# A change to a kernel

A Trainium2 kernel in raw Bass for eight cores. Each change is traced through the code before it is run; then its result is given, and at the end why.

## The inputs

From the reference program:

~~~python
kernel_name = 'mk_prb_d1_jaxref_1024_c22093'
def setup_inputs(seed: int = 0):
    np.random.seed(seed)
    _w = jnp.asarray
    def _L0_attn_setup():
        import jax, jax.numpy as jnp
        import numpy as np
        BSZ, T, DM, N = (8, 4096, 1024, 64)
        LN_EPS = 1e-05
        key = jax.random.key(seed)
        ks = jax.random.split(key, 7)
        return {'x': jax.random.normal(ks[0], (BSZ, T, DM), jnp.float32), 'log_A': jax.random.normal(ks[1], (DM, N), jnp.float32) * 0.01 - 4.0, 'B_param': jax.random.normal(ks[2], (DM, N), jnp.float32) * 0.01, 'C_param': jax.random.normal(ks[3], (DM, N), jnp.float32) * 0.01, 'D_param': jnp.ones((DM,), jnp.float32), 'log_dt': jax.random.normal(ks[4], (DM,), jnp.float32) * 0.01 - 4.0, 'ln_gamma': jnp.ones((DM,), jnp.float32), 'ln_beta': jnp.zeros((DM,), jnp.float32), 'W_out': jax.random.normal(ks[5], (DM, DM), jnp.float32) / np.sqrt(DM).astype(np.float32), 'b_out': jnp.zeros((DM,), jnp.float32)}
    _L0_attn_in = _L0_attn_setup()
    def _L0_ffn_setup():
        import jax, jax.numpy as jnp
        import numpy as np
        EMB = 1024
        FF = 4 * EMB
        def _ternary(w):
            scale = jnp.maximum(jnp.mean(jnp.abs(w)), 1e-08)
            w_t = jnp.clip(jnp.round(w / scale), -1.0, 1.0)
            return w + jax.lax.stop_gradient(w_t - w)
        key = jax.random.key(seed)
        kx, k1, k2, kb1, kb2 = jax.random.split(key, 5)
        x = jax.random.normal(kx, (4, 2048, EMB), dtype=jnp.float32)
        lim1 = 1.0 / np.sqrt(EMB)
        lim2 = 1.0 / np.sqrt(FF)
        W1 = jax.random.uniform(k1, (FF, EMB), jnp.float32, -lim1, lim1)
        b1 = jax.random.uniform(kb1, (FF,), jnp.float32, -lim1, lim1)
        W2 = jax.random.uniform(k2, (EMB, FF), jnp.float32, -lim2, lim2)
        b2 = jax.random.uniform(kb2, (EMB,), jnp.float32, -lim2, lim2)
        return {'x': x, 'W1': W1, 'b1': b1, 'W2': W2, 'b2': b2}
    _L0_ffn_in = _L0_ffn_setup()
    _d = {
        "L0_attn_x": _L0_attn_in["x"],
        "L0_attn_log_A": _L0_attn_in["log_A"],
        "L0_attn_B_param": _L0_attn_in["B_param"],
        "L0_attn_C_param": _L0_attn_in["C_param"],
        "L0_attn_D_param": _L0_attn_in["D_param"],
        "L0_attn_log_dt": _L0_attn_in["log_dt"],
        "L0_attn_ln_gamma": _L0_attn_in["ln_gamma"],
        "L0_attn_ln_beta": _L0_attn_in["ln_beta"],
        "L0_attn_W_out": _L0_attn_in["W_out"],
        "L0_attn_b_out": _L0_attn_in["b_out"],
        "L0_ffn_W1": _L0_ffn_in["W1"],
        "L0_ffn_b1": _L0_ffn_in["b1"],
        "L0_ffn_W2": _L0_ffn_in["W2"],
        "L0_ffn_b2": _L0_ffn_in["b2"],
    }
    _x0 = _d["L0_attn_x"]
    _d["L0_attn_x"] = jax.random.normal(jax.random.fold_in(jax.random.key(seed), 1), (8, 2048, 1024), dtype=_x0.dtype)
    del _x0
    return _d
~~~

## The kernel

This version passes the check below. Parts that the changes do not touch are left out, as marked.

~~~python
import math
import numpy as np
from contextlib import ExitStack
import concourse.bass as bass
import concourse.mybir as mybir
from concourse.bass_utils import run_bass_kernel_spmd
F32 = mybir.dt.float32
BF16 = mybir.dt.bfloat16
FP8 = mybir.dt.float8e4
U8 = mybir.dt.uint8
U32 = mybir.dt.uint32
AF = mybir.ActivationFunctionType
ALU = mybir.AluOpType
AX = mybir.AxisListType
T, D, NS, L, M, FF = 2048, 1024, 64, 128, 16, 4096
NU = 4
KX = 5
NKX = KX + 1
PAIRS = [(k, j) for k in range(NKX) for j in range(k + 1)]
NR = len(PAIRS)
NV = NR + NKX + 1
RW = 64
LAM0 = math.exp(-8.0)
TSn = 2048.0
EPS = 1e-5
NB, BT, NF, NP = 4, 512, 32, 16
ONE8, MINUS8 = 56.0, 184.0
NRES = 7
W1_ORDER = [7, 8, 9, 0, 10, 11, 1, 12, 13, 2, 14, 3, 4, 15, 5, 6]
W1_RANK = {p: i for i, p in enumerate(W1_ORDER)}
STREAM_SLOT = {7: 2, 8: 1, 9: 0, 10: 2, 11: 1, 12: 0, 13: 1, 14: 0, 15: 0}
# ... lines 32 to 37 stand in the diff
    ii = np.arange(L, dtype=np.float64)
    dif = ii[None, :] - ii[:, None]
    mask = dif >= 0
    cP = np.zeros((128, (NU + 1) * 128), dtype=np.float64)
    for k in range(NU):
# ... lines 43 to 62 left out
    for hf in range(2):
# ... lines 64 to 69 left out
def build_nc():
    nc = bass.Bass("TRN2", target_bir_lowering=False)
    def din(name, shape):
        return nc.dram_tensor(name, shape, F32, kind="ExternalInput")
    x_in = din("x", [T, D])
# ... lines 75 to 81 stand in the diff
    b2 = din("b2", [D])
    cP_in = din("cP", [128, (NU + 1) * 128])
    cQ_in = din("cQ", [128, M * NR])
    cWE_in = din("cWE", [NV, M * 128])
    cC_in = din("cC", [128, 514])
    cID_in = din("cID", [128, 128])
    out_t = nc.dram_tensor("out", [T, D], F32, kind="ExternalOutput")
# ... lines 89 to 110 left out
    w2q8 = at("w2q8", NF * 1024, FP8, a_W2Q)
# ... lines 112 to 127 left out
    woT = at("woT", 8 * 1024, BF16, a_H1)
    gm = [at(f"gm{k}", D, BF16, a_H1 + 16384 + 2048 * k) for k in range(NU + 1)]
    VTs = [at(f"VTs{i}", 512, BF16, a_H1 + 26624 + 1024 * i) for i in range(2)]
    Va = [at(f"Va{i}", 8 * RW, BF16, a_H1 + 28672 + 1024 * i) for i in range(2)]
    S = at("S", 8 * NR, F32, a_H1 + 30720)
    mst = at("mst", 8 * NR, F32, a_H1 + 31392)
    cQs = [at(f"cQsb{i}", NR, BF16, a_H1 + 32064 + 64 * i) for i in range(2)]
    gx = [at(f"gx{i}", 1024, F32, a_H2 + 4096 * i) for i in range(4)]
    yws = [at(f"yws{i}", D, F32, a_H2 + 16384 + 4096 * i) for i in range(2)]
    PF = at("PF", (NU + 1) * 128, F32, a_H2 + 28672)
    wv = [at("wv0", M * 128, BF16, a_H2 + 24576), at("wv1", M * 128, BF16, a_R)]
    PP = [at(f"PP{i}", (NU + 1) * 128, BF16, a_R + 4096 + 1280 * i) for i in range(2)]
    cQ = at("cQs", M * NR, F32, a_R + 6656)
    lA = at("lA_s", 512, F32, a_W2Q)
    lB = at("lB_s", 512, F32, a_W2Q + 2048)
    lC = at("lC_s", 512, F32, a_W2Q + 4096)
    dte = at("dte", 512, F32, a_W2Q + 6144)
    lG = at("lG", 512, F32, a_W2Q + 8192)
    wgD = at("wgD", 512, F32, a_W2Q + 10240)
    wk = [at(f"wk{k}", 512, F32, a_W2Q + 12288 + 2048 * k) for k in range(NKX)]
    wg = [at(f"wg{k}", 512, F32, a_W2Q + 24576 + 2048 * k) for k in range(NU)]
# ... lines 149 to 151 left out
    xr = [at(f"xr{i}", D, F32, a_XT + 8192 * i) for i in range(2)]
# ... lines 153 to 155 left out
    osb = [at(f"osb{i}", D, F32, a_XT + 24576 + 4096 * i) for i in range(2)]
# ... lines 157 to 160 left out
    def small(name, cols, dt=F32):
        return at(name, cols, dt, place(cols * (2 if dt == BF16 else 4)))
    cst = small("cst", 4)
    bns = small("bns", M * 12)
    mv = small("mv", 2 * M)
# ... lines 166 to 173 left out
    par = small("pars", NF + 24)
    b1s = par[:, 0:NF]
    gam8, bet8, D8 = (par[:, NF + 8 * i:NF + 8 * i + 8] for i in range(3))
    ab1 = small("ab1", NP)
    ab2 = small("ab2", NP)
# ... lines 179 to 184 stand in the diff
    pX = nc.alloc_psum_tensor("pX", [128, 1024], F32)
    pQ = nc.alloc_psum_tensor("pQ", [128, 1024], F32)
    pY = nc.alloc_psum_tensor("pY", [128, 1024], F32)
    pW = nc.alloc_psum_tensor("pW", [128, 1024], F32)
    ptile = [pX, pQ, pY, pW]
    pA = [t_[:, hf * 512:(hf + 1) * 512] for t_ in ptile for hf in range(2)]
    xbank = [pX[:, 0:512].bitcast(BF16), pX[:, 512:1024].bitcast(BF16)]
    vbank = pQ[:, 512:1024].bitcast(BF16)
    st = ExitStack()
    def sem(name):
        return st.enter_context(nc.semaphore(name))
    def bc_row(t, off, n=128, width=D):
        return bass.AP(t, off, [[0, n], [1, width]])
    with st:
        d_rows = sem("d_rows")
        d_cC = sem("d_cC")
        d_abc = sem("d_abc")
        d_x = [sem(f"d_x{i}") for i in range(4)]
        d_xl = [sem(f"d_xl{i}") for i in range(4)]
# ... lines 204 to 210 stand in the diff
        d_g2 = [sem(f"d_g2_{i}") for i in range(4)]
        d_p2 = [sem(f"d_p2_{i}") for i in range(3)]
        d_yw = [sem(f"d_yw{i}") for i in range(2)]
        d_tot = sem("d_tot")
# ... lines 215 to 218 left out
        d_out = [sem(f"d_out{i}") for i in range(2)]
        s_cst = sem("s_cst")
        s_zero = sem("s_zero")
        s_row = sem("s_row")
        s_exp = sem("s_exp")
        s_gh = sem("s_gh")
        s_w = sem("s_w")
        s_wgD = sem("s_wgD")
        s_wg = sem("s_wg")
        s_bc = sem("s_bc")
        s_gm = sem("s_gm")
        s_mom = sem("s_mom")
        s_var = sem("s_var")
# ... lines 232 to 234 left out
        s_xn = sem("s_xn")
# ... lines 236 to 240 left out
        s_vm = sem("s_vm")
        s_vtr = sem("s_vtr")
        s_vt = sem("s_vt")
# ... lines 244 to 247 left out
        s_ab1 = sem("s_ab1")
# ... lines 249 to 256 left out
        s_mm2 = sem("s_mm2")
        s_ep = sem("s_ep")
        with nc.Block() as blk:
            @blk.sync
            def _(sy):
                sy.dma_start(rows[0:2, :], rows_in.ap()).then_inc(d_rows, 16)
                for dst, o in ((lA, 0), (lB, 512), (lC, 1024)):
# ... lines 264 to 274 stand in the diff
                    elif p < NRES:
                        if p == 3:
                            sy.wait_ge(s_mom, 1)
                        sy.dma_start(kr[p - 3][:, :], src).then_inc(d_kr[p - 3], 16)
                    else:
# ... lines 280 to 288 stand in the diff
                    elif n == 1:
                        sy.wait_ge(s_xn, 16)
                    elif n == 2:
                        sy.wait_ge(d_yw[0], 16 * 8)
                        sy.wait_ge(d_yw[1], 16 * 8)
                    elif n == 3:
                        sy.wait_ge(s_ssm, M)
                    else:
                        sy.wait_ge(s_q1, NRES + n - 4 + 1)
                    sy.dma_start(g2[n % 4][:, :],
                                 w1_in.ap()[NRES + n, :, :]).then_inc(d_g2[n % 4], 16)
                def load_w2_sum(i):
                    if i < 4:
                        sy.wait_ge(s_q1, 3 + i + 1)
                    else:
                        sy.wait_ge(s_ab2, i - 3)
                    sy.dma_start(kr[i % 4][:, :],
                                 w2_in.ap()[W2_ORDER[i], :, :]).then_inc(d_kr[i % 4], 16)
                def load_w2(n):
                    if n == 0:
                        sy.wait_ge(s_mm1, NF)
                    elif n == 1:
                        sy.wait_ge(s_ssm, M)
                    elif n == 2:
                        sy.wait_ge(s_mm1, 2 * NF)
# ... lines 314 to 328 stand in the diff
                sy.wait_ge(s_tot2, 1)
                sy.dma_start(scr_t.ap(), tot[:, 1:2]).then_inc(d_tot, 16)
                sy.wait_ge(d_tot, 16)
                sy.dma_start(tb[:, :], bc_row(scr_t, 0, 128, 128)).then_inc(d_tb, 16)
                for n in range(2, NP - 3):
                    load_w2(n)
                sy.wait_ge(s_mm1, 3 * NF)
                sy.dma_start(bo_bc[:, :], bc_row(bout, 0)).then_inc(d_bias, 16)
                sy.dma_start(b2_bc[:, :], bc_row(b2, 0)).then_inc(d_bias, 16)
                def load_xy(e):
                    sl = slice(e * 128, (e + 1) * 128)
                    if e >= 2:
                        sy.wait_ge(s_ep, e - 1)
                    else:
                        sy.wait_ge(s_q2, NP)
                    sy.dma_start(xr[e % 2][:, :], x_in.ap()[sl, :]).then_inc(d_xr[e % 2], 16)
# ... lines 345 to 358 stand in the diff
                gp.memset(wv[1][:, :], 0.0)
                gp.memset(Va[0][:, :], 0.0)
                gp.memset(Va[1][:, :], 0.0).then_inc(s_zero, 1)
                gp.dma_start(cID[:, :], cID_in.ap()).then_inc(d_cid, 16)
                gp.dma_start(par[:, :], par_in.ap()).then_inc(d_par, 16)
                gp.dma_start(cQ[:, :], cQ_in.ap()).then_inc(d_par, 16)
                gp.dma_start(PF[:, :], cP_in.ap()).then_inc(d_par, 16)
# ... lines 366 to 391 stand in the diff
                ac.wait_ge(s_row, 1)
                ac.activation(dte[:, :], pY[:, 0:512], AF.Exp)
                ac.wait_ge(d_abc, 48)
                ac.activation(lA[:, :], lA[:, :], AF.Exp).then_inc(s_exp, 1)
# ... lines 396 to 405 stand in the diff
                    ac.wait_ge(s_var, g + 1)
                    ac.activation(sd.ap().unsqueeze(2)[:, 2 * g:2 * g + 2, :],
                                  mv3[:, 2 * g:2 * g + 2, 1:2], AF.Sqrt,
                                  bias=cst[:, 2:3]).then_inc(s_sq1, 1)
                def sqrt2(g):
                    ac.wait_ge(s_rs, g + 1)
                    ac.activation(sd2[:, 2 * g:2 * g + 2], y2[:, 2 * g:2 * g + 2], AF.Sqrt,
                                  bias=cst[:, 2:3]).then_inc(s_sq2, 1)
                def normalise(c):
                    ac.wait_ge(s_rs, c // 2 + 1)
                    if c >= 4:
                        ac.wait_ge(s_Q, c - 3)
                    ac.activation(xn[c % 4][:, :], gx[c % 4][:, :], AF.Identity,
                                  bias=sb[:, c:c + 1],
                                  scale=rstd[:, c:c + 1]).then_inc(s_xn, 1)
                def xT_evict(c):
                    ac.wait_ge(s_T, c + 1)
                    ac.activation(xT[:, c * 1024:(c + 1) * 1024], xbank[c % 2],
                                  AF.Copy, bias=0.0, scale=1.0).then_inc(s_xTev, 1)
                def VT_evict(c):
                    ac.wait_ge(s_vtr, c + 1)
                    if c >= 2:
                        ac.wait_ge(s_ssm, c - 1)
                    ac.activation(VTs[c % 2][:, :], vbank[:, 0:512], AF.Copy,
                                  bias=0.0, scale=1.0).then_inc(s_vt, 1)
                def abs1(n):
                    p = W1_ORDER[n]
                    if p >= NRES:
                        sl = STREAM_SLOT[p]
                        ac.wait_ge(d_rw[sl], 16 * (STREAM_USE[p] + 1))
                        src = dst = rw[sl]
                    else:
                        if p < 3:
                            ac.wait_ge(d_res1[p], 16)
                            src = res1[p]
                        else:
                            ac.wait_ge(d_kr[p - 3], 16)
                            src = kr[p - 3]
                        ac.wait_ge(s_ab1, n)
                        dst = junk
                    ac.activation(dst[:, :], src[:, :], AF.Abs,
                                  accum_out=ab1[:, n:n + 1]).then_inc(s_ab1, 1)
                def yT_evict(i):
                    ac.wait_ge(s_ssm, i + 1)
                    if i >= 2:
                        ac.wait_ge(s_wout, i - 1)
                    ac.activation(yT[i % 2][:, :], pY[:, :], AF.Copy,
                                  bias=0.0, scale=1.0).then_inc(s_yTev, 1)
                def yW_evict(i):
                    ac.wait_ge(s_wout, i + 1)
                    if i >= 2:
                        ac.wait_ge(d_yw[i % 2], 16 * (i // 2))
                    ac.activation(yws[i % 2][:, :], pW[:, :], AF.Copy,
# ... lines 459 to 479 stand in the diff
                        xT_evict(c + 2)
                    if c + 1 < M:
                        VT_evict(c + 1)
                    if c + 3 < M:
# ... lines 484 to 492 stand in the diff
                        yW_evict(c - 1)
                yW_evict(M - 1)
                def gelu(b, f):
                    n = b * NF + f
                    ac.wait_ge(s_mm1, n + 1)
                    ac.activation(h[b][:, f * BT:(f + 1) * BT], pA[n % 8], AF.Gelu,
                                  bias=b1s[:, f:f + 1]).then_inc(s_gelu, 1)
                def abs2(i):
                    ac.wait_ge(d_kr[i % 4], 16 * (i // 4 + 2))
                    if i < 13:
                        dst = kr[i % 4]
                    else:
                        ac.wait_ge(s_ab2, i)
                        dst = junk
                    ac.activation(dst[:, :], kr[i % 4][:, :], AF.Abs,
                                  accum_out=ab2[:, i:i + 1]).then_inc(s_ab2, 1)
                done = 0
# ... lines 510 to 516 stand in the diff
            def _(dv):
                dv.memset(cst[:, 0:1], 0.0)
                dv.memset(cst[:, 1:2], 1.0)
                dv.memset(cst[:, 2:3], EPS)
                dv.memset(cst[:, 3:4], 0.0)
                dv.memset(onesf[:, :], 1.0)
                dv.memset(tot[:, :], 0.0).then_inc(s_cst, 1)
                mv3 = mv.ap().rearrange("p (c two) -> p c two", two=2)
                def stats(c):
                    if c < 4:
                        dv.wait_ge(d_x[c], 16)
                    else:
# ... lines 529 to 541 stand in the diff
                    dv.reciprocal(rstd[:, cs], sd[:, cs])
                    dv.drain()
                    dv.tensor_tensor(vt1.ap().unsqueeze(2)[:, cs, :], mv3[:, cs, 1:2],
                                     rstd.ap().unsqueeze(2)[:, cs, :], ALU.mult)
                    dv.scalar_tensor_tensor(sb.ap().unsqueeze(2)[:, cs, :], mv3[:, cs, 0:1], -1.0,
                                            rstd.ap().unsqueeze(2)[:, cs, :],
                                            ALU.mult, ALU.mult)
                    dv.drain()
                    dv.tensor_tensor(y2[:, cs], vt1[:, cs], rstd[:, cs],
                                     ALU.mult).then_inc(s_rs, 1)
                    dv.tensor_scalar(sa[:, cs], rstd[:, cs], 1.0, None, ALU.add)
                def finish_pair2(g):
                    cs = slice(2 * g, 2 * g + 2)
                    dv.wait_ge(s_sq2, g + 1)
                    dv.reciprocal(rstd2[:, cs], sd2[:, cs])
                    dv.drain()
                def power(k):
                    dv.tensor_tensor(wk[k][:, :], wk[k - 1][:, :], lG[:, :],
                                     ALU.mult).then_inc(s_w, 1)
                def times_gamma(k):
                    dv.tensor_tensor(wg[k][:, :], wk[k][:, :], gh[:, :],
                                     ALU.mult).then_inc(s_wg, 1)
                dv.wait_ge(s_exp, 1)
# ... lines 565 to 624 stand in the diff
                                     ALU.mult).then_inc(s_u, 1)
                def make_V(c):
                    dv.wait_ge(s_Q, c)
                    if c == 1:
                        dv.tensor_copy(S3[:, :, :], q3).then_inc(s_S, 1)
                    else:
                        dv.tensor_tensor(S3[:, :, :], S3[:, :, :], q3, ALU.add).then_inc(s_S, 1)
                    dv.drain()
                    if c >= 2:
                        dv.wait_ge(s_vtr, c - 1)
# ... lines 635 to 640 stand in the diff
                        finish_pair(c // 2 + 2)
                    if c + 1 < M:
                        make_V(c + 1)
# ... lines 644 to 648 left out
                def set_threshold(src, o):
                    dv.tensor_scalar(thr[:, o:o + 1], src, 1.0 / (FF * D), 1e-8,
                                     ALU.mult, ALU.max)
                    dv.drain()
                    dv.tensor_scalar(thr[:, o + 1:o + 2], thr[:, o:o + 1], 0.5, None, ALU.mult)
                    dv.tensor_scalar(thr[:, o + 2:o + 3], thr[:, o:o + 1], -0.5, None, ALU.mult)
                    dv.drain()
                def quant(src, dst8, dstw, p, o, done):
                    cs = slice(p * 2048, (p + 1) * 2048)
# ... lines 658 to 662 left out
                    dv.drain()
                    dv.tensor_tensor(dstw[:, ws], dstw[:, ws], mbw[p % 2],
                                     ALU.bitwise_or).then_inc(done, 1)
                dv.wait_ge(s_ab1, NP)
                dv.tensor_reduce(tot[:, 0:1], ab1[:, :], AX.X, ALU.add).then_inc(s_tot1, 1)
# ... lines 668 to 679 left out
                dv.wait_ge(s_ab2, NP)
                dv.tensor_reduce(tot[:, 1:2], ab2[:, :], AX.X, ALU.add).then_inc(s_tot2, 1)
                dv.wait_ge(d_tb, 16)
                dv.tensor_reduce(tot[:, 2:3], tb[:, :], AX.X, ALU.add)
                dv.drain()
# ... lines 685 to 695 left out
                dv.drain()
                for e in range(M):
# ... lines 698 to 700 left out
                    dv.scalar_tensor_tensor(xr[i][:, :], xr[i][:, :], sa[:, e:e + 1],
                                            yr[i][:, :], ALU.mult, ALU.add)
                    dv.drain()
                    dv.scalar_tensor_tensor(xr[i][:, :], bo_bc[:, :], sb[:, e:e + 1],
                                            xr[i][:, :], ALU.add, ALU.add)
# ... lines 706 to 717 stand in the diff
                    for hf in range(2):
                        inst = te.matmul(ps[:, hf * 512:(hf + 1) * 512],
                                         cC[:, o + hf * 128:o + (hf + 1) * 128], src[:, :],
                                         start=True, stop=True)
                    inst.then_inc(s_bc, 1)
                def transpose_x(c):
                    te.wait_ge(s_xn, c + 1)
                    if c >= 2:
                        te.wait_ge(s_xTev, c - 1)
                    for b in range(8):
                        inst = te.transpose(xbank[c % 2][:, b * 128:(b + 1) * 128],
                                            xn[c % 4][:, b * 128:(b + 1) * 128], cID[:, :])
                    inst.then_inc(s_T, 1)
                def chunk_Q(c):
                    te.wait_ge(s_u, c + 1)
                    if c >= 1:
                        te.wait_ge(s_S, c)
                    for b in range(8):
                        inst = te.matmul(pQ[:, b * NR:(b + 1) * NR],
                                         xn[c % 4][:, b * 128:(b + 1) * 128], cQs[c % 2][:, :],
                                         start=True, stop=True)
                    inst.then_inc(s_Q, 1)
                def transpose_V(c):
                    te.wait_ge(s_vm, c + 1)
                    if c >= 1:
                        te.wait_ge(s_vt, c)
                    for i in range(4):
# ... lines 745 to 820 stand in the diff
                te.wait_ge(s_tot1, 1)
                te.matmul(pQ[:, 0:1], onesf[:, :], tot[:, 0:1],
                          start=True, stop=True).then_inc(s_sc, 1)
                wout(M - 1)
                def mm1(b, f):
# ... lines 826 to 830 left out
                    if n == 3:
                        te.wait_ge(s_vt, M)
# ... lines 833 to 839 left out
                    for k in range(8):
                        inst = te.matmul(pA[n % 8],
                                         w1q8[:, f * 1024 + k * 128:f * 1024 + (k + 1) * 128],
                                         x3[:, k, :, :], start=(k == 0), stop=(k == 7))
                    inst.then_inc(s_mm1, 1)
# ... lines 845 to 862 stand in the diff
                    for f in range(NF):
                        mm1(b, f)
                for b in range(NB):
                    mm2(b)
    return nc
def kernel(**inputs):
# ... lines 869 to 878 left out
    shared = {
# ... lines 880 to 882 left out
        "rows": np.ascontiguousarray(np.concatenate(
            [f["L0_attn_log_dt"].reshape(2, 512), f["L0_attn_ln_gamma"].reshape(2, 512),
             f["L0_attn_D_param"].reshape(2, 512), sel], axis=1)),
# ... lines 886 to 892 stand in the diff
            .reshape(NP, 128, 2048)),
        "w2": np.ascontiguousarray(
            f["L0_ffn_W2"].T.reshape(NP, 2, 128, D).transpose(0, 2, 1, 3).reshape(NP, 128, 2048)),
# ... lines 896 to 906 left out
~~~

## The check

Each version is built for the chip and then run in the instruction-level simulator with its race detector on. The run must end, and the outputs must be finite and agree with the reference within bounds. A version can fail by a data race, a semaphore race, a deadlock, NaN or inf, wrong values, a read of memory that it has not written, or a refusal by the build. The simulator fills memory that was never written with NaN and refuses most reads of bytes that still belong to an earlier tile.

## Change 1, to the kernel above

~~~diff
--- before.py
+++ after.py
@@ -32,6 +32,9 @@
 STREAM_PREV = {10: 7, 11: 8, 12: 9, 13: 11, 14: 12, 15: 14}
 STREAM_USE = {p: sum(1 for q in STREAM_SLOT if q < p and STREAM_SLOT[q] == STREAM_SLOT[p])
               for p in STREAM_SLOT}
+BC_ORDER = [NU] + list(range(NU))
+CUTS = [slice(0, 512), slice(512, 1024)]
+LAST_CUTS = [slice(0, 512), slice(512, 768), slice(768, 1024)]
 W2_ORDER = list(range(3, NP)) + [0, 1, 2]
 def _host_constants():
     c = {}
@@ -75,7 +78,7 @@
     abc_in = din("abc", [128, 3 * 512])
     rows_in = din("rows", [2, 3 * 512 + 128])
     par_in = din("par", [128, NF + 24])
-    wo_in = din("wo", [8, 128, D])
+    wo_in = din("wo", [4, 128, 2048])
     bout = din("bout", [D])
     w1_in = din("w1", [NP, 128, 2048])
     w2_in = din("w2", [NP, 128, 2048])
@@ -179,6 +182,7 @@
     tot = small("tot", 4)
     thr = small("thr", 8)
     onesf = small("onesf", 128)
+    dump = small("dump", 1)
     tb = small("tb", 128)
     nc.const_aps.register(F32, 0.0, cst[:, 0:1])
     nc.const_aps.register(F32, 1.0, cst[:, 1:2])
@@ -204,7 +208,7 @@
         d_par = sem("d_par")
         d_cid = sem("d_cid")
         d_we = sem("d_we")
-        d_wo = sem("d_wo")
+        d_wo = [sem(f"d_wo{i}") for i in range(2)]
         d_res1 = [sem(f"d_res1_{i}") for i in range(3)]
         d_kr = [sem(f"d_kr{i}") for i in range(4)]
         d_rw = [sem(f"d_rw{i}") for i in range(3)]
@@ -264,11 +268,13 @@
                     sy.dma_start(dst[:, :], abc_in.ap()[:, o:o + 512]).then_inc(d_abc, 16)
                 sy.dma_start(cC[:, :], cC_in.ap()).then_inc(d_cC, 16)
                 for c in range(4):
-                    if c == 3:
-                        sy.wait_ge(d_x[1], 16)
                     sy.dma_start(gx[c][:, :],
                                  x_in.ap()[c * 128:(c + 1) * 128, :]).then_inc(d_x[c], 16)
-                for p in W1_ORDER:
+                def load_x(c):
+                    sy.wait_ge(s_xn, c - 3)
+                    sy.dma_start(gx[c % 4][:, :],
+                                 x_in.ap()[c * 128:(c + 1) * 128, :]).then_inc(d_xl[c % 4], 16)
+                def load_w1_sum(p):
                     src = w1_in.ap()[p, :, :]
                     if p < 3:
                         sy.dma_start(res1[p][:, :], src).then_inc(d_res1[p], 16)
@@ -280,9 +286,14 @@
                         sl = STREAM_SLOT[p]
                         if p in STREAM_PREV:
                             sy.wait_ge(s_ab1, W1_RANK[STREAM_PREV[p]] + 1)
-                        elif sl == 2:
-                            sy.wait_ge(d_x[2], 16)
                         sy.dma_start(rw[sl][:, :], src).then_inc(d_rw[sl], 16)
+                load_x(4)
+                load_x(5)
+                sy.wait_ge(d_wo[0], 32)
+                for n in range(NP):
+                    load_w1_sum(W1_ORDER[n])
+                    if n + 6 < M:
+                        load_x(n + 6)
                 def load_w1_again(n):
                     if n == 0:
                         sy.wait_ge(s_xn, 14)
@@ -314,15 +325,12 @@
                     else:
                         sy.wait_ge(s_q2, n + 1)
                     sy.dma_start(p2[n % 3][:, :], w2_in.ap()[3 + n, :, :]).then_inc(d_p2[n % 3], 16)
-                for n in range(4):
+                for n in range(6):
                     load_w1_again(n)
-                for i in range(4):
-                    load_w2_sum(i)
-                load_w1_again(4)
-                for n in range(5, NP - NRES):
+                for n in range(6, NP - NRES):
+                    load_w2_sum(n - 6)
                     load_w1_again(n)
-                    load_w2_sum(n - 1)
-                for i in range(NP - NRES - 1, NP):
+                for i in range(NP - NRES - 6, NP):
                     load_w2_sum(i)
                 load_w2(0)
                 load_w2(1)
@@ -345,14 +353,18 @@
                     sy.dma_start(yr[e % 2][:, :], scr_yw.ap()[sl, :]).then_inc(d_yr[e % 2], 16)
                 load_xy(0)
                 load_xy(1)
-                for e in range(M):
+                for e in range(M - 1):
                     sy.wait_ge(s_ep, e + 1)
                     sy.dma_start(out_t.ap()[e * 128:(e + 1) * 128, :],
                                  osb[e % 2][:, :]).then_inc(d_out[e % 2], 16)
                     if e + 2 < M:
                         load_xy(e + 2)
+                for i, cs in enumerate(LAST_CUTS):
+                    sy.wait_ge(s_ep, M + i)
+                    sy.dma_start(out_t.ap()[(M - 1) * 128:M * 128, cs],
+                                 osb[1][:, cs]).then_inc(d_out[1], 16)
                 sy.wait_ge(d_out[0], 16 * 8)
-                sy.wait_ge(d_out[1], 16 * 8)
+                sy.wait_ge(d_out[1], 16 * (7 + len(LAST_CUTS)))
             @blk.gpsimd
             def _(gp):
                 gp.memset(wv[0][:, :], 0.0)
@@ -366,26 +378,16 @@
                 gp.wait_ge(s_zero, 1)
                 gp.dma_start(wv[0][0:NV, :], cWE_in.ap()).then_inc(d_we, 16)
                 gp.dma_start(wv[1][RW:RW + NV, :], cWE_in.ap()).then_inc(d_we, 16)
-                gp.wait_ge(s_exp, 1)
-                for b in range(8):
-                    gp.dma_start(woT[:, b * 1024:(b + 1) * 1024],
-                                 wo_in.ap()[b, :, :]).then_inc(d_wo, 16)
-                def load_x(c):
-                    gp.wait_ge(s_xn, c - 3)
-                    gp.dma_start(gx[c % 4][:, :],
-                                 x_in.ap()[c * 128:(c + 1) * 128, :]).then_inc(d_xl[c % 4], 16)
+                gp.wait_ge(d_x[1], 16)
+                for q in range(4):
+                    gp.dma_start(woT[:, q * 2048:(q + 1) * 2048],
+                                 wo_in.ap()[q, :, :]).then_inc(d_wo[q // 2], 16)
                 def store_yw(i):
                     gp.wait_ge(s_yWev, i + 1)
                     gp.dma_start(scr_yw.ap()[i * 128:(i + 1) * 128, :],
                                  yws[i % 2][:, :]).then_inc(d_yw[i % 2], 16)
-                for c in range(4, 7):
-                    load_x(c)
-                for c in range(M):
-                    if c + 7 < M:
-                        load_x(c + 7)
-                    if c >= 1:
-                        store_yw(c - 1)
-                store_yw(M - 1)
+                for i in range(M):
+                    store_yw(i)
             @blk.scalar
             def _(ac):
                 ac.wait_ge(s_cst, 1)
@@ -396,10 +398,12 @@
                 ac.wait_ge(s_row, 2)
                 ac.activation(gh[:, :], pQ[:, 0:512], AF.Copy, bias=0.0,
                               scale=1.0).then_inc(s_gh, 1)
+                ac.activation(dump[:, :], cst[:, 0:1], AF.Sqrt, bias=cst[:, 2:3])
                 mv3 = mv.ap().rearrange("p (c two) -> p c two", two=2)
-                def gm_evict(k):
-                    ac.wait_ge(s_bc, k + 1)
-                    ps = pW if k % 2 == 0 else pY
+                def gm_evict(i):
+                    k = BC_ORDER[i]
+                    ac.wait_ge(s_bc, i + 1)
+                    ps = pW if i % 2 == 0 else pY
                     ac.activation(gm[k][:, :], ps[:, :], AF.Copy, bias=0.0,
                                   scale=1.0).then_inc(s_gm, 1)
                 def sqrt1(g):
@@ -459,21 +463,19 @@
                                   bias=0.0, scale=1.0).then_inc(s_yWev, 1)
                 gm_evict(0)
                 gm_evict(1)
+                gm_evict(2)
                 sqrt1(0)
-                gm_evict(2)
+                gm_evict(3)
                 normalise(0)
+                gm_evict(4)
+                sqrt2(0)
                 normalise(1)
-                gm_evict(3)
-                sqrt2(0)
-                gm_evict(4)
                 xT_evict(0)
-                xT_evict(1)
                 sqrt1(1)
                 VT_evict(0)
                 normalise(2)
+                xT_evict(1)
                 sqrt2(1)
-                abs1(0)
-                done = 1
                 for c in range(M):
                     yT_evict(c)
                     if c + 2 < M:
@@ -484,9 +486,10 @@
                         normalise(c + 3)
                     if c % 2 == 1 and c // 2 + 2 < 8:
                         sqrt2(c // 2 + 2)
-                    if done < NP:
-                        abs1(done)
-                        done += 1
+                    if 1 <= c < M - 1:
+                        abs1(c - 1)
+                    if c >= M - 2:
+                        abs1(c)
                     if c % 2 == 0 and c // 2 + 2 < 8:
                         sqrt1(c // 2 + 2)
                     if c >= 1:
@@ -510,7 +513,7 @@
                 for b in range(NB):
                     for f in range(NF):
                         gelu(b, f)
-                        if done < NP and b * NF + f == 5 + 3 * done:
+                        if done < NP and b * NF + f == 22 + 3 * done:
                             abs2(done)
                             done += 1
             @blk.vector
@@ -529,13 +532,15 @@
                         dv.wait_ge(d_xl[c % 4], 16 * (c // 4))
                     dv.bn_stats(bns[:, c * 12:c * 12 + 6], gx[c % 4][:, 0:512])
                     dv.bn_stats(bns[:, c * 12 + 6:c * 12 + 12], gx[c % 4][:, 512:1024])
+                def aggregate(g):
+                    dv.bn_aggr(mv[:, 4 * g:4 * g + 2], bns[:, 24 * g:24 * g + 12])
+                    dv.bn_aggr(mv[:, 4 * g + 2:4 * g + 4],
+                               bns[:, 24 * g + 12:24 * g + 24]).then_inc(s_var, 1)
                 def stats_pair(g):
                     stats(2 * g)
                     stats(2 * g + 1)
                     dv.drain()
-                    dv.bn_aggr(mv[:, 4 * g:4 * g + 2], bns[:, 24 * g:24 * g + 12])
-                    dv.bn_aggr(mv[:, 4 * g + 2:4 * g + 4],
-                               bns[:, 24 * g + 12:24 * g + 24]).then_inc(s_var, 1)
+                    aggregate(g)
                 def finish_pair(g):
                     cs = slice(2 * g, 2 * g + 2)
                     dv.wait_ge(s_sq1, g + 1)
@@ -565,60 +570,45 @@
                 dv.wait_ge(d_abc, 48)
                 dv.tensor_tensor(lA[:, :], lA[:, :], dte[:, :], ALU.mult)
                 dv.tensor_tensor(lB[:, :], lB[:, :], dte[:, :], ALU.mult)
-                dv.drain()
-                dv.tensor_scalar(lG[:, :], lA[:, :], LAM0, -TSn, ALU.subtract, ALU.mult)
-                dv.tensor_tensor(wk[0][:, :], lC[:, :], lB[:, :], ALU.mult).then_inc(s_w, 1)
-                dv.drain()
                 dv.wait_ge(s_gh, 1)
                 dv.wait_ge(s_row, 3)
-                times_gamma(0)
-                power(1)
                 dv.tensor_tensor(wgD[:, :], gh[:, :], pQ[:, 512:1024],
                                  ALU.mult).then_inc(s_wgD, 1)
                 dv.drain()
+                dv.tensor_tensor(wk[0][:, :], lC[:, :], lB[:, :], ALU.mult).then_inc(s_w, 1)
+                dv.tensor_scalar(lG[:, :], lA[:, :], LAM0, -TSn, ALU.subtract, ALU.mult)
+                dv.drain()
+                times_gamma(0)
+                power(1)
+                dv.drain()
                 times_gamma(1)
                 power(2)
-                stats_pair(0)
+                stats(0)
+                dv.drain()
                 times_gamma(2)
                 power(3)
+                stats(1)
                 dv.drain()
+                aggregate(0)
                 times_gamma(3)
                 power(4)
                 dv.drain()
                 power(5)
                 finish_pair(0)
-                stats_pair(1)
-                finish_pair2(0)
                 v3 = [Va[i].ap().rearrange("p (b r) -> p b r", r=RW) for i in range(2)]
                 m3 = mst.ap().rearrange("p (b r) -> p b r", r=NR)
                 S3 = S.ap().rearrange("p (b r) -> p b r", r=NR)
                 q3 = pQ[:, 0:8 * NR].rearrange("p (b r) -> p b r", r=NR)
-                dv.wait_ge(s_mom, 1)
-                dv.wait_ge(d_par, 48)
-                dv.wait_ge(s_zero, 1)
-                for k in range(NKX):
-                    r0 = k * (k + 1) // 2
-                    dv.tensor_tensor(
-                        m3[:, :, r0:r0 + k + 1],
-                        pQ[:, k * 8:k * 8 + 8].unsqueeze(2).to_broadcast([128, 8, k + 1]),
-                        gam8.unsqueeze(2).to_broadcast([128, 8, k + 1]), ALU.mult)
-                for i in range(2):
-                    dv.tensor_tensor(
-                        v3[i][:, :, NR:NR + NKX],
-                        pQ[:, 0:8 * NKX].rearrange("p (k b) -> p b k", b=8),
-                        bet8.unsqueeze(2).to_broadcast([128, 8, NKX]), ALU.mult)
-                    inst = dv.tensor_tensor(v3[i][:, :, NR + NKX:NR + NKX + 1],
-                                            D8.unsqueeze(2), bet8.unsqueeze(2), ALU.mult)
-                inst.then_inc(s_vm, 1)
-                finish_pair(1)
                 def make_u(c):
                     dv.wait_ge(s_xn, c + 1)
-                    if c == 0:
-                        dv.wait_ge(s_gm, NU + 1)
                     if c >= 2:
                         dv.wait_ge(s_ssm, c - 1)
                     for k in range(NU + 1):
+                        if c == 0:
+                            dv.wait_ge(s_gm, BC_ORDER.index(k) + 1)
                         dv.tensor_tensor(u[c % 2][k][:, :], xn[c % 4][:, :], gm[k][:, :], ALU.mult)
+                    if c == 0:
+                        finish_pair2(0)
                     dv.tensor_scalar(cQs[c % 2][:, :], cQ[:, c * NR:(c + 1) * NR],
                                      rstd2[:, c:c + 1], None, ALU.mult)
                     dv.tensor_scalar(PP[c % 2][:, :], PF[:, :], rstd2[:, c:c + 1], None,
@@ -635,6 +625,28 @@
                     dv.tensor_tensor(v3[c % 2][:, :, 0:NR], S3[:, :, :], m3[:, :, :],
                                      ALU.mult).then_inc(s_vm, 1)
                 make_u(0)
+                stats(2)
+                dv.wait_ge(s_mom, 1)
+                dv.wait_ge(d_par, 48)
+                dv.wait_ge(s_zero, 1)
+                for i in range(2):
+                    dv.tensor_tensor(
+                        v3[i][:, :, NR:NR + NKX],
+                        pQ[:, 0:8 * NKX].rearrange("p (k b) -> p b k", b=8),
+                        bet8.unsqueeze(2).to_broadcast([128, 8, NKX]), ALU.mult)
+                    dv.tensor_tensor(v3[i][:, :, NR + NKX:NR + NKX + 1],
+                                     D8.unsqueeze(2), bet8.unsqueeze(2), ALU.mult)
+                for k in range(NKX):
+                    r0 = k * (k + 1) // 2
+                    inst = dv.tensor_tensor(
+                        m3[:, :, r0:r0 + k + 1],
+                        pQ[:, k * 8:k * 8 + 8].unsqueeze(2).to_broadcast([128, 8, k + 1]),
+                        gam8.unsqueeze(2).to_broadcast([128, 8, k + 1]), ALU.mult)
+                inst.then_inc(s_vm, 1)
+                stats(3)
+                dv.drain()
+                aggregate(1)
+                finish_pair(1)
                 finish_pair2(1)
                 for c in range(M):
                     if c % 2 == 1 and c // 2 + 2 < 8:
@@ -706,12 +718,12 @@
                     dv.drain()
                     if e >= 2:
                         dv.wait_ge(d_out[i], 16 * (e // 2))
-                    dv.wait_ge(s_mm2, 2 * e + 1)
-                    dv.tensor_tensor(osb[i][:, 0:512], ptile[e % 4][:, 0:512], xr[i][:, 0:512],
-                                     ALU.add)
-                    dv.wait_ge(s_mm2, 2 * e + 2)
-                    dv.tensor_tensor(osb[i][:, 512:1024], ptile[e % 4][:, 512:1024],
-                                     xr[i][:, 512:1024], ALU.add).then_inc(s_ep, 1)
+                    for n, cs in enumerate(LAST_CUTS if e == M - 1 else CUTS):
+                        dv.wait_ge(s_mm2, 2 * e + n + 1)
+                        inst = dv.tensor_tensor(osb[i][:, cs], ptile[e % 4][:, cs], xr[i][:, cs],
+                                                ALU.add)
+                        if e == M - 1 or n == 1:
+                            inst.then_inc(s_ep, 1)
             @blk.tensor
             def _(te):
                 def bc_pair(ps, src, o):
@@ -745,76 +757,83 @@
                         inst = te.transpose(vbank[:, i * 128:(i + 1) * 128],
                                             Va[c % 2][:, i * 128:(i + 1) * 128], cID[:, :])
                     inst.then_inc(s_vtr, 1)
-                def ssm(c):
+                def ssm_local(c):
                     te.wait_ge(s_u, c + 1)
-                    te.wait_ge(s_vt, c + 1)
                     if c >= 1:
                         te.wait_ge(s_yTev, c)
                     for hb in range(2):
-                        blocks = range(4 * hb, 4 * hb + 4)
                         for k in range(NU + 1):
-                            for b in blocks:
+                            for b in range(4 * hb, 4 * hb + 4):
                                 bs = slice(b * 128, (b + 1) * 128)
                                 te.matmul(pY[:, bs], u[c % 2][k][:, bs],
                                           PP[c % 2][:, k * 128:(k + 1) * 128],
                                           start=(k == 0 and b == 4 * hb), stop=False)
-                        for b in blocks:
-                            inst = te.matmul(pY[:, b * 128:(b + 1) * 128],
-                                             VTs[c % 2][:, (b // 2) * 128:(b // 2 + 1) * 128],
-                                             wv[b % 2][:, c * 128:(c + 1) * 128],
-                                             start=False, stop=(b == 4 * hb + 3))
+                def ssm_state(c):
+                    te.wait_ge(s_vt, c + 1)
+                    for b in range(8):
+                        inst = te.matmul(pY[:, b * 128:(b + 1) * 128],
+                                         VTs[c % 2][:, (b // 2) * 128:(b // 2 + 1) * 128],
+                                         wv[b % 2][:, c * 128:(c + 1) * 128],
+                                         start=False, stop=(b % 4 == 3))
                     inst.then_inc(s_ssm, 1)
                 def wout(i):
                     te.wait_ge(s_yTev, i + 1)
                     if i >= 1:
                         te.wait_ge(s_yWev, i)
                     for hf in range(2):
+                        if i == 0:
+                            te.wait_ge(d_wo[hf], 32)
                         for b in range(8):
+                            q = hf * 4096 + b * 512
                             inst = te.matmul(pW[:, hf * 512:(hf + 1) * 512],
                                              yT[i % 2][:, b * 128:(b + 1) * 128],
-                                             woT[:, b * 1024 + hf * 512:b * 1024 + (hf + 1) * 512],
+                                             woT[:, q:q + 512],
                                              start=(b == 0), stop=(b == 7))
                     inst.then_inc(s_wout, 1)
+                def keep_warm(n):
+                    for _ in range(n):
+                        te.matmul(pX[:, 0:128], onesf[:, :], onesf[:, :], start=True, stop=True)
+                te.wait_ge(s_cst, 1)
+                keep_warm(5)
                 te.wait_ge(d_rows, 16)
                 for i, dst in enumerate((pY[:, 0:512], pQ[:, 0:512], pQ[:, 512:1024])):
                     te.matmul(dst, rows[0:2, 1536:1664], rows[0:2, i * 512:(i + 1) * 512],
                               start=True, stop=True).then_inc(s_row, 1)
+                keep_warm(6)
                 te.wait_ge(d_cC, 16)
+                te.wait_ge(s_wgD, 1)
+                bc_pair(pW, wgD, 256)
+                te.wait_ge(s_exp, 1)
                 for k in range(NU):
                     te.wait_ge(s_wg, k + 1)
-                    if k == 1:
-                        te.wait_ge(s_exp, 1)
-                    if k >= 2:
-                        te.wait_ge(s_gm, k - 1)
-                    bc_pair(pW if k % 2 == 0 else pY, wg[k], 0)
-                te.wait_ge(s_wgD, 1)
-                te.wait_ge(s_gm, NU - 1)
-                bc_pair(pW, wgD, 256)
+                    if k >= 1:
+                        te.wait_ge(s_gm, k)
+                    bc_pair(pY if k % 2 == 0 else pW, wg[k], 0)
+                te.wait_ge(d_cid, 16)
+                transpose_x(0)
                 for k in range(NKX):
                     te.wait_ge(s_w, k + 1)
                     for j in range(4):
-                        o = k * 8 + j
                         inst = te.matmul(
                             pQ[:, k * 8:k * 8 + 8].rearrange("p (h j) -> p j h", j=4)[:, j, :],
                             wk[k][:, j * 128:(j + 1) * 128], cC[:, 512:514],
                             start=True, stop=True)
                 inst.then_inc(s_mom, 1)
-                te.wait_ge(d_cid, 16)
-                transpose_x(0)
-                transpose_x(1)
-                transpose_V(0)
+                te.wait_ge(s_gm, NU + 1)
                 te.wait_ge(d_we, 32)
-                te.wait_ge(s_gm, NU + 1)
                 for c in range(M):
-                    if c + 1 < M:
+                    if c >= 1 and c + 1 < M:
                         chunk_Q(c)
-                    ssm(c)
+                    ssm_local(c)
+                    if c == 0:
+                        transpose_V(0)
+                        transpose_x(1)
+                        chunk_Q(0)
+                    ssm_state(c)
                     if c + 2 < M:
                         transpose_x(c + 2)
                     if c + 1 < M:
                         transpose_V(c + 1)
-                    if c == 1:
-                        te.wait_ge(d_wo, 16 * 8)
                     if c >= 1:
                         wout(c - 1)
                 te.wait_ge(s_S, M - 1)
@@ -845,18 +864,19 @@
                 def mm2(b):
                     for tk in range(4):
                         e = b * 4 + tk
+                        cuts = LAST_CUTS if e == M - 1 else CUTS
                         if e < 4:
                             te.wait_ge(s_gelu, 3 * NF + 24 + 2 * e + 2)
                         else:
                             te.wait_ge(s_ep, e - 3)
-                        for hf in range(2):
+                        for cs in cuts:
                             for f in range(NF):
-                                if e == 0 and hf == 0 and f % 2 == 0:
+                                if e == 0 and cs.start == 0 and f % 2 == 0:
                                     te.wait_ge(s_q2, f // 2 + 1)
                                 inst = te.matmul(
-                                    ptile[e % 4][:, hf * 512:(hf + 1) * 512],
+                                    ptile[e % 4][:, cs],
                                     h[b][:, f * BT + tk * 128:f * BT + (tk + 1) * 128],
-                                    w2q8[:, f * 1024 + hf * 512:f * 1024 + (hf + 1) * 512],
+                                    w2q8[:, f * 1024 + cs.start:f * 1024 + cs.stop],
                                     start=(f == 0), stop=(f == NF - 1))
                             inst.then_inc(s_mm2, 1)
                 for b in range(NB):
@@ -886,7 +906,9 @@
         "par": np.ascontiguousarray(np.concatenate(
             [f["L0_ffn_b1"].reshape(NF, 128).T, cols(f["L0_attn_ln_gamma"]),
              cols(f["L0_attn_ln_beta"]), cols(f["L0_attn_D_param"])], axis=1)),
-        "wo": np.ascontiguousarray(f["L0_attn_W_out"].T.reshape(8, 128, D)),
+        "wo": np.ascontiguousarray(
+            f["L0_attn_W_out"].T.reshape(2, 4, 128, 2, 512).transpose(3, 0, 2, 1, 4)
+            .reshape(4, 128, 2048)),
         "bout": f["L0_attn_b_out"],
         "w1": np.ascontiguousarray(
             f["L0_ffn_W1"].reshape(NP, 2, 128, 8, 128).transpose(0, 4, 1, 3, 2)
~~~

### Trace

1. Inventory in diff order.
 - Constants `BC_ORDER`, `CUTS`, `LAST_CUTS`; `wo` reshaped to [4,128,2048]; new `dump`; `d_wo` becomes two semaphores.
 - Sync: x tiles 4 to 15 move here and interleave with the W1 sum loads; throttles on `d_x` go; `d_wo[0]` wait added; W1-again and W2-sum loads reordered; last output stored in three pieces.
 - GpSimd: `s_exp` wait replaced by `d_x[1]`; four woT DMAs; only yw stores remain in the loop.
 - Scalar: early Sqrt into `dump`; gm evictions in `BC_ORDER`; prologue, abs1 and abs2 moved.
 - Vector: `wgD` first; stats split; `make_u(0)` moved ahead of the moment block; final adds cut in three.
 - Tensor: `keep_warm` on pX bank 0; broadcasts reordered; ssm split; last mm2 in three cuts.
 - Host: `wo` layout.

2. Broadcast banks. Is pY still being read when it is overwritten? Order is wgD to pW, wg0 to pY, wg1 to pW, wg2 to pY, wg3 to pW. pY held the dt row until the Exp, and `te.wait_ge(s_exp, 1)` precedes wg0. wg1 waits `s_gm` 1 (pW evicted), wg2 waits 2, wg3 waits 3. Eviction i waits `s_bc` i+1 and uses pW for even i. `BC_ORDER` gives gm4, gm0, gm1, gm2, gm3. Consistent.

3. Row banks in pQ. wgD reads `pQ[:, 512:1024]` after `s_row` 3. Moments write bank 0 of pQ after `s_w`, and wk[0] now follows `dv.wait_ge(s_gh, 1)`, so the Scalar read of `pQ[:, 0:512]` is finished. Each `power(k)` reads a wk written before an intervening drain: wk0/lG then drain then power(1), drain, power(2), drain, power(3), drain, power(4), drain, power(5).

4. `keep_warm` reads `onesf`, written before the memset that raises `s_cst`, which Tensor awaits. It writes `pX[:, 0:128]`, later overwritten by transposes from the same engine. `dump` reads `cst` after `s_cst`; Sqrt(0+EPS) is finite.

5. Prologue circularity. Vector reaches `finish_pair(0)` needing sqrt1(0); Scalar gets there after gm_evict(2), which needs wg[1], already produced. normalise(0) needs `s_rs` 1; transpose_x(0) then the moments follow. `make_u(0)` needs `s_gm` 5 and sqrt2(0), both ahead of any Scalar wait on later Vector work. sqrt1(1) waits `s_var` 2, raised after stats(3); that block needs `s_mom`, already issued by Tensor before `s_gm` 5. transpose_V(0) waits `s_vm` 1, raised by the last m3 write. No cycle.

6. Moved reads in `make_u(0)`. Before the change Vector ran `dv.wait_ge(d_par, 48)` and then, later, `make_u(0)`. After it, the call order is `make_u(0)`, `stats(2)`, `dv.wait_ge(s_mom, 1)`, `dv.wait_ge(d_par, 48)`. Inside `make_u(0)` stand `dv.tensor_scalar(cQs[c % 2][:, :], cQ[:, c * NR:(c + 1) * NR], ...)` and `dv.tensor_scalar(PP[c % 2][:, :], PF[:, :], ...)`. The writers are `gp.dma_start(cQ[:, :], cQ_in.ap()).then_inc(d_par, 16)` and the PF DMA beside it. `d_par` reports their landing.

7. Does another chain order them? Vector's earlier waits in the printed lines are `s_exp`, `d_abc`, `s_gh`, `s_row`, `d_x[0..1]`, `s_sq1`, `s_xn` 1, `s_gm` 1 to 5 and `s_sq2`. Behind these, Scalar waited on `s_cst`, `s_row`, `d_abc`, `s_bc`, `s_var`, `s_rs`; Tensor on `s_cst`, `d_rows`, `d_cC`, `s_wgD`, `s_exp`, `s_wg`, `s_gm`. None includes `d_par`. `d_cid` gates transpose_x(0), but it belongs to another DMA on the same queue, and the Trainium skill's DMA page says DMAs on one queue are not ordered at completion; anyway `make_u(0)` does not depend on that transpose. The read of cQ and PF at c = 0 is therefore unordered with the DMA writes. This is a data race, whether or not the DMA usually lands in time.

8. Va and pQ: `v3` writes follow `s_zero`; chunk_Q(0) overwrites pQ bank 0 after transpose_V(0) waited `s_vm` 1, so moment reads are over. c = 1 runs chunk_Q(1) with `s_S` 1; chunks 0 to 14 are all issued once.

9. Sync order with Scalar. Load n=4 (p=10) needs `s_ab1` 1, from abs1(0) at c = 1; x up to 9 is loaded by then. n=5 needs 2, n=8 (p=13) needs 6, reached at c = 6, with x13 loaded at n=7. n=10 needs 8 with x15 already loaded. abs1 runs 0 to 13 at c = 1 to 14, then 14 and 15: sixteen. No deadlock. g2 loads n = 4, 5 need `s_q1` 8 and 9, independent of `s_ab2`. abs2's last position is 22 + 45 = 67, below 128.

10. woT. Host index is (half, b-pair group, partition, ...): q = 2·hf + group, four blocks of 512 each, so block b sits at hf·4096 + b·512, as `wout` reads. `d_wo[hf]` waits 32 for two DMAs. What sat at a_H1 earlier under the removed `s_exp` wait is partly left out; no finding rests on it.

11. Final cuts. For e = 15 the tile is pW. Cut 1 is columns 512:768 and cut 2 is 768:1024; bank 1 of pW spans 512:1024. Counts match: `s_mm2` 31, 32, 33 and `s_ep` 16, 17, 18; `d_out[1]` ends at 16·10. After `s_mm2` 32 Vector reads `ptile[3][:, 512:768]` while Tensor streams 32 matmuls into columns 768:1024, with no wait between those cuts. The PSUM page of the Trainium skill says a TensorE write and a VectorE read in one bank and quadrant collide even at disjoint columns. This is a second unordered pair, a PSUM bank conflict.

12. Ranking. The cQ/PF read comes in the prologue and lacks any ordering on every schedule; the pW bank overlap comes at the very end. Both are of the same class. The detector should report the missing order. The forecast is a data race at `make_u(0)`.

Verdict before the run: it fails with a data race (chance of passing: 4 in 100).

### Result

The version failed with a data race.

~~~text
RaceCondition: Single-core race (core 0)
READ(cQs_108) without proper synchronization with prior op WRITE(cQs_108) that updates d_par to 32, but this READ only waited on d_par >= 0. The prior op is SDMA packets on SWDGE queue 0 (qPoolDynamic) engines 0,1,2,3,4,5,6,7,8,9,10,11,12,13,14,15 (#2 on engine 0).
Prior Instruction I-397 :  PL DMACopy out=[dt.float32@cQs_108_set:[[336, 128], [1, 336]]] in=[dt.float32@cQ_set:[[336, 128], [1, 336]]] queue=qPoolDynamic mode=Copy oob_is_err=True cce_op=AluOpType.bypass single_packet=False ant_dge_precooked=False  update:S[d_par]+=16
Current Instruction I-1097 : DVE TensorScalarPtr out=[dt.bfloat16@cQsb0_95_set:[[21, 128], [1, 21]]] in=[dt.float32@cQs_108_set:[[336, 128], [1, 21]], dt.float32@rstd2_148_set:[[16, 128], [1, 1]]] op0=AluOpType.mult reverse0=False op1=AluOpType.bypass reverse1=False apply_transpose=False is_tensor_scalar_addr=False is_scalar_tensor_tensor=False is_tensor_tensor_scan=False negate_second_output=False 
~~~

## Trying a fix

Steps 6 and 7 found this fault: I-1097 reads `cQs_108` in `make_u(0)` with `d_par` awaited at 0, against I-397, which brings it to 32. PF is equally exposed, so `d_par` 48 must precede both reads. Step 11's shared pW bank is mended too, through pX.

~~~diff
--- before.py
+++ after.py
@@ -609,4 +609,5 @@
                         dv.tensor_tensor(u[c % 2][k][:, :], xn[c % 4][:, :], gm[k][:, :], ALU.mult)
                     if c == 0:
+                        dv.wait_ge(d_par, 48)
                         finish_pair2(0)
                     dv.tensor_scalar(cQs[c % 2][:, :], cQ[:, c * NR:(c + 1) * NR],
@@ -628,5 +629,4 @@
                 stats(2)
                 dv.wait_ge(s_mom, 1)
-                dv.wait_ge(d_par, 48)
                 dv.wait_ge(s_zero, 1)
                 for i in range(2):
@@ -721,5 +721,6 @@
                     for n, cs in enumerate(LAST_CUTS if e == M - 1 else CUTS):
                         dv.wait_ge(s_mm2, 2 * e + n + 1)
-                        inst = dv.tensor_tensor(osb[i][:, cs], ptile[e % 4][:, cs], xr[i][:, cs],
+                        ps = pX[:, 0:256] if n == 2 else ptile[e % 4][:, cs]
+                        inst = dv.tensor_tensor(osb[i][:, cs], ps, xr[i][:, cs],
                                                 ALU.add)
                         if e == M - 1 or n == 1:
@@ -870,10 +871,13 @@
                         else:
                             te.wait_ge(s_ep, e - 3)
-                        for cs in cuts:
+                        for n, cs in enumerate(cuts):
+                            ps = pX[:, 0:256] if n == 2 else ptile[e % 4][:, cs]
+                            if n == 2:
+                                te.wait_ge(s_ep, M - 3)
                             for f in range(NF):
                                 if e == 0 and cs.start == 0 and f % 2 == 0:
                                     te.wait_ge(s_q2, f // 2 + 1)
                                 inst = te.matmul(
-                                    ptile[e % 4][:, cs],
+                                    ps,
                                     h[b][:, f * BT + tk * 128:f * BT + (tk + 1) * 128],
                                     w2q8[:, f * 1024 + cs.start:f * 1024 + cs.stop],
~~~

The moved wait puts all three `d_par` DMAs before the cQ and PF reads; they are issued without waiting on Vector, so no cycle arises. The third cut now goes to pX, whose last reader is the add of e = 12, covered by `s_ep` 13. Vector reaches that count without Tensor's last cut. The main risk left is another reordered access whose buffer is placed by left-out lines, such as woT or junk. Chance of passing: 80 in 100.

The patched version failed with a data race.

~~~text
RaceCondition: Single-core race (core 0)
WRITE(xT_49) without proper synchronization with prior op WRITE(rwC_59) which is Activation instruction #58, but this WRITE is only synchronized with Activation instructions through #56.
Prior Instruction I-573 : ACT Activation out=[dt.float32@rwC_59_set:[[2048, 128], [1, 2048]], dt.float32@ab1_152_set+4:[[16, 128], [1, 1]]] in=[dt.float32@rwC_59_set:[[2048, 128], [1, 2048]], 0, 1, 0] func=ActivationFunctionType.Abs  update:S[s_ab1]++1
Current Instruction I-581 : ACT Activation out=[dt.bfloat16@xT_49_set+8192:[[16384, 128], [1, 1024]]] in=[dt.bfloat16@pX_set:[[2048, 128], [1, 1024]], 0, 1, 0] func=ActivationFunctionType.Copy  update:S[s_xTev]++1
~~~

### A second try, on top of the first

The first try cured its fault: the race on `cQs_108` is gone, and another shows that it hid. I-573 is `abs1(4)`: the +4 is its `ab1` column, and p = 10 uses `rw[2]`, `rwC_59`. I-581 writes `xT_49` at element 8192, chunk 8, so the two buffers share bytes. The change moved `abs1(4)` from c = 3 to c = 5; `xT_evict(8)` follows at c = 6, synchronized only through Activation instruction #56, not #58. Queue order is not completion. Slot 1, last used by `abs1(8)` at c = 9, likely meets chunk 12 at c = 10 in the same way. From chunk 8, each eviction must await the sums already issued: at iteration c - 2 that count is c - 3, which gives 5 and 9. A wait there keeps the new schedule.

~~~diff
--- before.py
+++ after.py
@@ -425,4 +425,6 @@
                 def xT_evict(c):
                     ac.wait_ge(s_T, c + 1)
+                    if c >= 8:
+                        ac.wait_ge(s_ab1, c - 3)
                     ac.activation(xT[:, c * 1024:(c + 1) * 1024], xbank[c % 2],
                                   AF.Copy, bias=0.0, scale=1.0).then_inc(s_xTev, 1)
~~~

Evictions 8 to 15 wait for `s_ab1` counts 5 to 12, each raised by an abs1 earlier in Scalar's own program, and later increments are issued only after the wait. `abs1(11)` at c = 12 precedes `xT_evict(15)` at c = 13, so no new cycle forms. What weighs against it is placement in left-out lines: slot 0 or junk may share bytes with a buffer whose user relied on the earlier abs1 schedule. Chance of passing: 77 in 100.

The patched version passed the check.

The run confirms that the reported races on cQ and `xT` are gone (not run on a chip). The patch cures them but adds more order than needed: "each eviction must await the sums already issued" is false. The last sum on `rwC_59` is `abs1(4)`, so count 5 at chunk 8 covers that buffer for every later eviction too, and the counts 6 to 8 that chunks 9 to 11 await are not needed for it. Count 9 for chunk 12 rests on left-out placement, and some overlap of sums with evictions is given up. No run tested the pX hunks or the PF read alone.

## Why change 1 failed

The rule for the first fault is the Trainium skill's DMA page: only the full completion increment shows that the data has landed. In the passing kernel `dv.wait_ge(d_par, 48)` stood before `make_u(0)`. A chip could read stale SBUF bytes if the DMA came late; likely it lands in time on most runs (not run).

The second fault is a write after a write on one engine: an earlier place in Scalar's program does not show that `abs1(4)` has finished writing. Before the change a chain did. `abs1(4)` stood at c = 3, ahead of `yT_evict(5)`; that eviction raises `s_yTev` to 6, which `ssm(6)` awaited before Tensor issued `transpose_x(8)`, and `xT_evict(8)` waits for `s_T` 9. In the changed version `abs1(4)` stands after `yT_evict(5)` and after `normalise(8)` in c = 5, so that chain no longer covers it.

The trace in hindsight. The forecast of the first failure was right, and steps 6 and 7 decided it: the lost `d_par` wait, then the search for another chain. The trace missed the second race. Step 9 followed the new abs1 schedule for deadlock alone and did not ask whether the streamed W1 slots share bytes with `xT`, or which later Scalar write relied on a sum having finished. The buffer addresses are unprinted, so the printed lines alone could raise that question but not settle it.

One slip: step 10's "b-pair group" is wrong, since `reshape(2, 4, 128, 2, 512)` gives groups of four blocks; its offset `hf·4096 + b·512` is right. The other counts recompute: `s_mm2` 31 to 33, `s_ep` 16 to 18, `d_out[1]` at 16·10, last abs2 at 67.

Step 11's pW conflict was reported by no run. The PSUM page supports it as harmful. The patched version lacks it: the third cut goes to `pX[:, 0:256]` after `te.wait_ge(s_ep, M - 3)`, that is 13, when e = 12 has been read out. Step 10 left the earlier contents of `a_H1` open, as unprinted; the last run reported nothing there.

To carry over. When a call is moved ahead of a block that begins with waits, list every buffer the call reads and find, for each DMA-filled one, what shows that DMA complete before the new position, usually a wait on that DMA's own semaphore, on this engine or on one that a chain of waits ties to it. When an instruction is moved later in its own engine's program, find the next writer of any bytes it touches and the next reader of any bytes it writes, aliased buffers included, and, unless both are TensorE matmuls or transposes (writes from different row tiles of one tiling mode into one PSUM bank and quadrant still need it), a wait, direct or through other engines, or an explicit drain, that shows the moved instruction complete. When an output bank is cut into pieces that are read while later pieces are computed, check that a piece being read and a piece being written never share a PSUM bank and quadrant.
